# A change to a kernel

A Trainium2 kernel in raw Bass. Each change is traced through the code before it is run; then its result is given, and at the end why.

## The inputs

From the reference program:

~~~python
kernel_name = 'mk_flamingo_gated_d2_seqx_r8_f2ac7b'
~~~

The reference program's inputs, by name, type and shape:

~~~text
x: float32 [64, 128, 128]
ctx_1024: float32 [64, 77, 128]
g_xattn: float32 [2]
g_ffn: float32 [2]
L0_xattn_fm_w: float32 [8, 8]
L0_xattn_fm_b: float32 [8]
L0_xattn_fc_w: float32 [128, 256]
L0_xattn_fc_b: float32 [128]
L0_ffn_router_w: float32 [8, 128]
L0_ffn_actor_w1: float32 [50, 128]
L0_ffn_actor_b1: float32 [50]
L0_ffn_actor_w2: float32 [6, 50]
L0_ffn_actor_b2: float32 [6]
L0_ffn_gate_w: float32 [8, 336, 128]
L0_ffn_up_w: float32 [8, 336, 128]
L0_ffn_down_w: float32 [8, 128, 336]
L1_xattn_Wq: float32 [128, 128]
L1_xattn_bq: float32 [128]
L1_xattn_Wk: float32 [128, 128]
L1_xattn_bk: float32 [128]
L1_xattn_Wv: float32 [128, 128]
L1_xattn_bv: float32 [128]
L1_xattn_Wo: float32 [128, 128]
L1_xattn_bo: float32 [128]
L1_xattn_rel_key_table: float32 [257, 8]
L1_xattn_rel_value_table: float32 [257, 8]
L1_ffn_Wg: float32 [128, 8]
L1_ffn_W1: float32 [8, 128, 256]
L1_ffn_W2: float32 [8, 256, 128]
~~~

## The kernel

This version passes the check below. Parts that the changes do not touch are left out, as marked.

~~~python
from contextlib import ExitStack
import concourse.bass as bass
from concourse import mybir
F32 = mybir.dt.float32
F16 = mybir.dt.float16
BF16 = mybir.dt.bfloat16
ALU = mybir.AluOpType
ACT = mybir.ActivationFunctionType
AX_X = mybir.AxisListType.X
P = 128
D = 128
KC = 77
NH = 16
HD = D // NH
VSCALE = 1 / 8
FD = 2 * HD
# ... lines 17 to 19 left out
QC = 8
QG = P // QC
KT = KC + P - QC
# ... lines 23 to 25 left out
NE = 8
GB = 4
GT = GB * P
AH = 50
MAX_K = 6
# ... lines 31 to 33 left out
FULL = NE * (I0 // P)
HALF = P // 2
REST = I0 % P - HALF
# ... lines 37 to 42 stand in the diff
        return
    eng.wait_ge(sem, value)
def inside(n, lo, hi):
    return lo <= n < hi if isinstance(n, int) else True
def slots(eng, first, lo, hi, last, body):
    for n in range(first, lo):
# ... lines 49 to 57 left out
def layernorm_constants(nc, name, stats, mean, rstd, B, shift=None):
    with ExitStack() as ctx:
        def sb(n, w):
            return ctx.enter_context(nc.sbuf_tensor(f"{name}_{n}", [P, w], F32))
# ... lines 62 to 66 left out
            def _(act):
                act.wait_ge(step, 6)
                nc.scalar.activation(sd[:, :], var[:, :], ACT.Sqrt).then_inc(root, 1)
# ... lines 70 to 96 left out
def load_x(nc, B, x, x_all, stats):
    G = 4
    with ExitStack() as ctx:
        loaded = [ctx.enter_context(nc.semaphore(f"x_loaded{g}")) for g in range(G)]
        with nc.Block(name="load") as block:
            @block.sync
            def _(sp):
                for g in range(G):
                    own = slice(g * B // G, (g + 1) * B // G)
                    sp.dma_start(x_all[:, own, :], x[:, own, :]).then_inc(loaded[g], 16)
            @block.vector
            def _(dve):
                for g in range(G):
# ... lines 110 to 116 stand in the diff
            return ctx.enter_context(nc.sbuf_tensor("a0_" + n, s, d))
        def parts(n, s):
            return [sb(f"{n}_{k}", s, F16) for k in ("high", "low")]
        def ps(n):
            return ctx.enter_context(nc.psum_tensor("a0_" + n, [P, 512], F32))
        def sem(n):
            own_semaphores.append(nc.alloc_semaphore("a0_" + n))
            return own_semaphores[-1]
# ... lines 125 to 129 left out
        xn = [sb(f"xn{p}", [P, D]) for p in range(2)]
# ... lines 131 to 135 left out
        mixed_t = [sb(f"mixed_t{p}", [P, 2, P]) for p in range(2)]
        top = [sb(f"top{k}", [P, HQ]) for k in range(4)]
        prob = [sb(f"prob{k}", [P, HQ, KC]) for k in range(4)]
# ... lines 139 to 144 stand in the diff
        prep_ps, fin_ps = ps("prep"), ps("fin")
        weights_in, ctx_in = sem("weights_in"), [sem(f"ctx_in{p}") for p in range(2)]
        weights_ready = sem("weights_ready")
        xn_ready, xn_t, xn_copied = sem("xn_ready"), sem("xn_t"), sem("xn_copied")
# ... lines 149 to 157 left out
        LO, HI, LAST = 4, B - 4, B + 3
        WEIGHTS = [(w_rep, io["fm_w"]), (w_sign, io["fm_sign"]), (b_rep, io["fm_b"]), (b_sign, io["row_sign"]),
                   (head_mask, io["head_mask"]), (fc_b, io["fc_b"])]
        with nc.Block(name="a0") as block:
            @block.sync
            def _(sp):
# ... lines 164 to 166 left out
                def slot(n, p):
                    if inside(n, 0, B):
                        wait(sp, z_ready, n - 1)
                        sp.dma_start(xc[p][:, P:P + KC], io["ctx"][:, n, :]).then_inc(ctx_in[p], 16)
                slots(sp, 0, LO, HI, B, slot)
            @block.tensor
            def _(pe):
                def prep_turn(n, p):
                    if inside(n, 0, B):
                        pe.wait_ge(xn_ready, n + 1)
                        wait(pe, value_low, n - 1)
                        wait(pe, feat_ready, n)
                        nc.tensor.transpose(prep_ps[:, 0:P], xn[p][:, :], ident[:, :]).then_inc(xn_t, 1)
                def prep_z(n, p):
                    if inside(n, 0, B):
# ... lines 182 to 188 stand in the diff
                        mm.then_inc(z_ready, 1)
                def prep_value(n, p):
                    if inside(n, 0, B):
                        pe.wait_ge(feat_ready, min(n + 2, B) if isinstance(n, int) else n + 2)
                        for c in range(2):
                            mm = nc.tensor.transpose(prep_ps[0:KC, P * c:P * (c + 1)], feat[p][:, c, P:P + KC],
                                                     ident[:, :])
                        mm.then_inc(value_t, 1)
                def scores(n, p, c):
                    if inside(n, 0, B):
                        pe.wait_ge(kfeat_ready, 2 * n + c + 1)
                        wait(pe, shifted, 4 * n + 2 * c)
                        for r in range(2):
                            own = slice(HALF * r, HALF * (r + 1))
# ... lines 203 to 267 left out
            def _(act):
                def copy_xn(n, p):
                    if inside(n, 0, B):
                        act.wait_ge(xn_t, n + 1)
                        wait(act, z_ready, n - 1)
                        nc.scalar.activation(xc[p][:, 0:P], prep_ps[:, 0:P], ACT.Copy).then_inc(xn_copied, 1)
# ... lines 274 to 308 left out
                def normalize(n, p):
                    if inside(n, 0, B):
                        wait(act, xn_t, n - 1)
                        nc.scalar.activation(xn[p][:, :], x_all[:, n, :], ACT.Identity, bias=xn_shift[:, n, :],
                                             scale=rstd[:, n, :]).then_inc(xn_ready, 1)
                def slot(n, p):
                    o = 1 - p
                    exp(n - 1, 3)
                    copy_xn(n + 1, o)
                    normalize(n + 3, o)
# ... lines 319 to 323 left out
                    features(n + 1, o)
                    exp(n, 1)
                    high_value(n, p)
# ... lines 327 to 333 stand in the diff
                for p in range(2):
                    for k in range(2):
                        nc.gpsimd.memset(vfeat[p][k][:, :, FD:FD + 1], VSCALE * (1 - k))
                def low_prob(n):
                    if inside(n, 0, B):
                        pool.wait_ge(prob_3_whole, n + 1)
                        pool.wait_ge(prob_high, 4 * n + 4)
                        nc.gpsimd.tensor_tensor(prob_t[3][1][:, :, :], prob_3[:, :, :], prob_t[3][0][:, :, :],
                                                ALU.subtract).then_inc(prob_3_low, 1)
                def mask_keys(n, p):
                    if inside(n, 0, B):
                        pool.wait_ge(feat_ready, n + 1)
                        wait(pool, score_ready, 4 * n - 4)
                        for c in range(2):
                            nc.gpsimd.tensor_tensor(
                                kfeat[p][:, c, :, :], feat[p][:, c, P:P + KC].unsqueeze(1).broadcast_to([P, HQ, KC]),
                                own_mask[:, :].unsqueeze(2).broadcast_to([P, HQ, KC]), ALU.mult).then_inc(kfeat_ready, 1)
                def add_bias(n):
                    if inside(n, 0, B):
                        nc.gpsimd.tensor_tensor(x_all[:, n, :], x_all[:, n, :], fc_b[:, :],
                                                ALU.add).then_inc(x_biased, 1)
# ... lines 355 to 362 stand in the diff
                dve.wait_ge(weights_in, 16 * (len(WEIGHTS) + 1))
                nc.vector.tensor_tensor(
                    fm_w[:, :, :].rearrange("r c (g e) -> r (c g) e", e=HD),
                    w_rep[:, :].unsqueeze(1).broadcast_to([P, 2 * 8 * 2, HD]),
                    w_sign[:, :].unsqueeze(2).broadcast_to([P, 2 * 8 * 2, HD]), ALU.mult).then_inc(weights_ready, 1)
                nc.vector.tensor_tensor(own_mask[:, :], head_mask[:, 0:HQ], head_mask[:, HQ:2 * HQ],
                                        ALU.add).then_inc(weights_ready, 1)
                nc.vector.tensor_tensor(fm_b[:, :], b_rep[:, :], b_sign[:, :], ALU.mult).then_inc(weights_ready, 1)
                nc.vector.tensor_scalar(fc_w[:, :, :], fc_w[:, :, :], gates[:, 0:1], None,
                                        ALU.mult).then_inc(weights_ready, 1)
# ... lines 373 to 445 left out
        loaded = [ctx.enter_context(nc.semaphore(f"{name}_loaded{k}")) for k in range(len(parts))]
        high_ready = ctx.enter_context(nc.semaphore(f"{name}_high_ready"))
        stage = [ctx.enter_context(nc.sbuf_tensor(f"{name}_stage{k}", list(high.shape), F32))
                 for k, (_, high, _, _) in enumerate(parts)]
        with nc.Block(name=name) as block:
            @block.sync
            def _(sp):
                for k, (t, (src, _, _, _)) in enumerate(zip(stage, parts)):
                    sp.dma_start(t[:, :, :], src).then_inc(loaded[k], 16)
            @block.scalar
            def _(act):
                for k, (t, (_, high, _, scale)) in enumerate(zip(stage, parts)):
                    act.wait_ge(loaded[k], 16)
                    nc.scalar.activation(high, t[:, :, :], ACT.Copy, scale=scale).then_inc(high_ready, 1)
            @block.vector
            def _(dve):
                for k, (t, (_, high, low, scale)) in enumerate(zip(stage, parts)):
                    dve.wait_ge(high_ready, k + 1)
                    flat = [v.rearrange("p a b -> p (a b)") for v in (t[:, :, :], high, low)]
                    nc.vector.scalar_tensor_tensor(out=flat[2], in0=flat[0], scalar=scale, in1=flat[1],
                                                   op0=ALU.mult, op1=ALU.subtract)
def whole(t, src):
    return [(t[:, :, :], src)]
def inner_columns(t, src):
    by_expert = src[:, 0, :].rearrange("p (e i) -> p e i", e=NE)
    cuts, to = [], 0
# ... lines 472 to 475 left out
    return cuts
def inner_rows(t, src):
    s = src.rearrange("r (e c) d -> r e c d", c=C0)
    full = t[:, 0:FULL, :].rearrange("r (e k) d -> r e k d", k=2)
    half = t[:, FULL:FULL + NE // 2, :]
    cuts = [(full[0:R0, :, 0, :], s[:, :, 0, :]), (full[R0:P, :, 0, :], s[0:P - R0, :, 1, :]),
            (full[0:2 * R0 - P, :, 1, :], s[P - R0:R0, :, 1, :]), (full[2 * R0 - P:P, :, 1, :], s[0:2 * P - 2 * R0, :, 2, :])]
    for h in range(2):
        own = s[2 * P - 2 * R0:2 * P - 2 * R0 + HALF, :, 2, :].rearrange("r (e h) d -> r e h d", h=2)[:, :, h, :]
        cuts.append((half[HALF * h:HALF * (h + 1), :, :], own))
# ... lines 486 to 689 stand in the diff
            return ctx.enter_context(nc.sbuf_tensor(f"{name}_{n}", s, F32))
        probs, rank, cmp_ = sb("probs", [P, B, NE]), sb("rank", [P, B, NE]), sb("cmp", [P, B, NE])
        one, total = sb("one", [P, B]), sb("total", [P, B])
        after = sb("after", [P, NE])
        first, allowed, best = sb("first", [P, MAX_K]), sb("allowed", [P, B]), sb("best", [P, B])
        if s_dram is not None:
            by_expert, turned = sb("by_expert", [P, NE, B]), sb("turned", [P, NE * B])
            turn_ps = ctx.enter_context(nc.psum_tensor(f"{name}_turn_ps", [P, NE * B], F32))
            scores_ready, turn_ready, turn_copied, stored = (ctx.enter_context(nc.semaphore(f"{name}_{n}"))
                                                             for n in ("scores_ready", "turn", "copied", "stored"))
# ... lines 700 to 716 left out
            def _(act):
                act.wait_ge(step, 2)
                nc.scalar.activation(probs[:, :, :], probs[:, :, :], ACT.Exp).then_inc(exped, 1)
                if s_dram is not None:
                    act.wait_ge(turn_ready, 1)
                    nc.scalar.activation(turned[:, :], turn_ps[:, :], ACT.Copy).then_inc(turn_copied, 1)
            if s_dram is not None:
                @block.tensor
                def _(pe):
                    pe.wait_ge(scores_ready, 1)
                    flat = by_expert[:, :, :].rearrange("q e n -> q (e n)")
                    for c in range(NE * B // P):
                        mm = nc.tensor.transpose(turn_ps[:, P * c:P * (c + 1)], flat[:, P * c:P * (c + 1)], ident[:, :])
                    mm.then_inc(turn_ready, 1)
# ... lines 731 to 775 left out
def scored_experts(nc, name, B, x_high, x_low, x_all, s_dram, w_in, w_down, stats):
    G, M, RING, LAG, BANKS = B // GB, M0, 7, 4, 3
    with ExitStack() as ctx:
        def sb(n, s, d=F32, k=RING):
            return [ctx.enter_context(nc.sbuf_tensor(f"{name}_{n}{j}", s, d)) for j in range(k)]
        def ps(n, k):
            return [ctx.enter_context(nc.psum_tensor(f"{name}_{n}{p}", [P, GT], F32)) for p in range(k)]
        def sem(n):
            return ctx.enter_context(nc.semaphore(f"{name}_{n}"))
        act_out, hidden = sb("act_out", [P, GT]), sb("hidden", [P, GT])
        high, low = sb("high", [P, GT], F16), sb("low", [P, GT], F16)
# ... lines 787 to 789 left out
        gate_ready, up_ready, act_ready, hidden_ready = sem("gate"), sem("up"), sem("act"), sem("hidden")
        scaled, high_ready, low_ready, down_done = sem("scaled"), sem("high"), sem("low"), sem("down")
# ... lines 792 to 917 left out
def experts(nc, name, B, x_high, x_low, x_all, scores, w_in, w_down, rows, per, lag, banks, out=None, stats=None):
    G, M = B // GB, NE * per
    with ExitStack() as ctx:
        def sb(n, s, d=F32):
            return [ctx.enter_context(nc.sbuf_tensor(f"{name}_{n}{k}", s, d)) for k in range(RING)]
        def ps(n, k):
            return [ctx.enter_context(nc.psum_tensor(f"{name}_{n}{p}", [P, GT], F32)) for p in range(k)]
        def sem(n):
            return ctx.enter_context(nc.semaphore(f"{name}_{n}"))
        act_out, hidden = sb("act_out", [rows, GT]), sb("hidden", [rows, GT])
        high, low = sb("high", [rows, GT], F16), sb("low", [rows, GT], F16)
        in_ps = [ps(f"in{k}_", banks) for k in range(len(w_in))]
        y_ps = ps("y", 2)
        in_ready, act_ready, hidden_ready = sem("in_ready"), sem("act_ready"), sem("hidden_ready")
        high_ready, low_ready, down_done = sem("high_ready"), sem("low_ready"), sem("down_done")
# ... lines 933 to 1037 left out
                def _(sp):
                    def group(g):
                        sp.wait_ge(x_ready, NE * (g + 1))
                        sp.dma_start(by_group[0][:, g, :], by_group[1][:, g, :]).then_inc(x_stored, 16)
                    by_group = [t.rearrange("q (g t) d -> q g (t d)", t=GB) for t in (out, x_all[:, :, :])]
                    groups(sp, group)
                    sp.wait_ge(x_stored, 16 * G)
def relative_attention(nc, B, io, x_all, stats, mean, rstd, xn_shift, ident, gates, q_dram, r_dram):
    with ExitStack() as ctx:
        def sb(n, s, d=F32):
            return ctx.enter_context(nc.sbuf_tensor("a1_" + n, s, d))
        def parts(n, s):
            return [sb(f"{n}_{k}", s, F16) for k in ("high", "low")]
        def ps(n):
            return ctx.enter_context(nc.psum_tensor("a1_" + n, [P, 512], F32))
        def sem(n):
            return ctx.enter_context(nc.semaphore("a1_" + n))
        w_q, w_rows, w_k, w_v = (parts(n, [P, 1, D]) for n in ("w_q", "w_rows", "w_k", "w_v"))
# ... lines 1056 to 1064 left out
        w_o, w_out = sb("w_o", [P, D]), parts("w_out", [P, D])
        b_q, b_k, b_v, b_o = sb("b_q", [P, 1]), sb("b_k", [P, 1]), sb("b_v", [P, P]), sb("b_o", [P, D])
        b_rows, head_mask, high_rows = sb("b_rows", [P, D]), sb("head_mask", [P, NH]), sb("high_rows", [P, 1])
        xn = [sb(f"xn{p}", [P, D]) for p in range(2)]
        xt = [parts(f"xt{p}", [P, P]) for p in range(2)]
# ... lines 1070 to 1093 left out
        weights_in, weights_ready, bias_ready = sem("weights_in"), sem("weights_ready"), sem("bias_ready")
        w_out_high, w_out_low, table_ready = sem("w_out_high"), sem("w_out_low"), sem("table_ready")
        cleared, q_zeroed = sem("cleared"), sem("q_zeroed")
        q_out, q_in, r_out, r_in = ([sem(f"{n}{p}") for p in range(2)] for n in ("q_out", "q_in", "r_out", "r_in"))
        xn_ready, xn_t = sem("xn_ready"), sem("xn_t")
# ... lines 1099 to 1109 left out
        FIRST, LO, HI, LAST = -4, 4, B - 4, B + 4
# ... lines 1111 to 1138 left out
                def slot(n, p):
                    read_relative(n - 2, p)
                    write_queries(n + 2, p)
                    write_relative(n - 1, 1 - p)
# ... lines 1143 to 1269 left out
                def copy_xn(n, p):
                    if inside(n, 0, B):
                        act.wait_ge(xn_t, n + 1)
                        wait(act, proj_ready, n - 1)
                        nc.scalar.activation(xt[p][0][:, :], prep_ps[:, 0:P], ACT.Copy).then_inc(xt_high, 1)
# ... lines 1275 to 1294 left out
                def normalize(n, p):
                    if inside(n, 0, B):
                        wait(act, xn_t, n - 1)
                        nc.scalar.activation(xn[p][:, :], x_all[:, n, :], ACT.Identity, bias=xn_shift[:, n, :],
                                             scale=rstd[:, n, :]).then_inc(xn_ready, 1)
# ... lines 1300 to 1381 left out
                def slot(n, p):
                    o = 1 - p
                    mask_queries(n + 1, o)
                    add_relative(n - 3, o)
                    add_bias(n)
                    divide(n - 3, o)
# ... lines 1388 to 1502 left out
def flamingo_kernel(nc, io, out):
    B = io["x"].shape[1]
    with ExitStack() as ctx:
        def sb(n, s):
            return ctx.enter_context(nc.sbuf_tensor(n, s, F32))
        x_all = sb("x_all", [P, B, D])
        stats, mean, rstd = sb("stats", [P, B, 6]), sb("mean", [P, B, 1]), sb("rstd", [P, B, 1])
        xn_shift = sb("xn_shift", [P, B, 1])
        ident, gates = sb("ident", [P, P]), sb("gates", [P, 4])
        consts_in = ctx.enter_context(nc.semaphore("consts_in"))
        gates_ready = ctx.enter_context(nc.semaphore("gates_ready"))
        with nc.Block(name="consts") as block:
            @block.scalar
            def _(act):
                act.dma_start(ident[:, :], io["ident"]).then_inc(consts_in, 16)
# ... lines 1518 to 1527 stand in the diff
        with ExitStack() as layer:
            def parts(n, s):
                return [layer.enter_context(nc.sbuf_tensor(f"{n}_{k}", s, F16)) for k in ("high", "low")]
            actor = layer.enter_context(nc.sbuf_tensor("actor", [P, B // GB, GB * MAX_K], F32))
# ... lines 1532 to 1540 stand in the diff
        q_dram = [nc.dram_tensor(f"queries{p}", [QG * Q_PITCH], F16).ap() for p in range(2)]
        r_dram = [nc.dram_tensor(f"relative_values{p}", [P, D], F32).ap() for p in range(2)]
        relative_attention(nc, B, io, x_all, stats, mean, rstd, xn_shift, ident, gates, q_dram, r_dram)
        layernorm_constants(nc, "ln3", stats, mean[:, :, 0], rstd[:, :, 0], B)
        with ExitStack() as layer:
# ... lines 1546 to 1553 stand in the diff
    B = a["x"].shape[0]
    row = np.arange(P)
    tile = np.tile
    d = {}
    d["x"] = a["x"].transpose(1, 0, 2)
    d["ident"] = np.eye(P, dtype=np.float32)
    d["gates"] = tile(np.stack([a["g_xattn"][0], a["g_ffn"][0], a["g_xattn"][1], a["g_ffn"][1]])[None, :], (P, 1))
# ... lines 1561 to 1573 left out
    d["actor_b2"] = tile(a["L0_ffn_actor_b2"][None, :], (P, 1))
# ... lines 1575 to 1604 left out
    io = {k: nc.dram_tensor(f"in_{k}", v.shape, mybir.dt.from_np(v.dtype), kind="ExternalInput").ap()
          for k, v in arrays.items()}
# ... lines 1607 to 1610 left out
~~~

## The check

Each version is built for the chip and then run in the instruction-level simulator with its race detector on. The run must end, and the outputs must be finite and agree with the reference within bounds. A version can fail by a data race, a semaphore race, a deadlock, NaN or inf, wrong values, a read of memory that it has not written, or a refusal by the build. The simulator fills memory that was never written with NaN and refuses most reads of bytes that still belong to an earlier tile.

## Change 1, to the kernel above

~~~diff
--- before.py
+++ after.py
@@ -37,6 +37,8 @@
 TILES = NE + NE // 2 + 1
 I1, R1, C1 = 256, 128, 2
 WSCALE = 256.0
+ROUTER_ROW = 32
+GELU_CUBE = 0.044715
 RING = 8
 def wait(eng, sem, value):
     if isinstance(value, int) and value <= 0:
@@ -110,7 +112,7 @@
                     dve.wait_ge(loaded[g], 16)
                     for n in range(g * B // G, (g + 1) * B // G):
                         nc.vector.bn_stats(stats[:, n, :], x_all[:, n, :])
-def feature_attention(nc, B, io, x_all, stats, mean, rstd, xn_shift, ident, gates):
+def feature_attention(nc, B, io, x_all, stats, mean, rstd, xn_shift, ident, gates, weights):
     with ExitStack() as ctx:
         own_semaphores = []
         def sb(n, s, d=F32):
@@ -139,6 +141,13 @@
         prob_t = [parts(f"prob_t{k}", [KC, HQ, P]) for k in range(4)]
         prob_3 = sb("prob_3", [KC, HQ, P])
         rden = [sb(f"rden{p}", [P, NH]) for p in range(2)]
+        stage = [sb(f"stage{k}", list(high.shape)) for k, (_, high, _, _) in enumerate(weights)]
+        stage_cuts = [cut(t, src) for t, (src, _, _, cut) in zip(stage, weights)]
+        stage_in = [sem(f"stage{k}_in") for k in range(len(weights))]
+        split = [[t[:, :, :].rearrange("p a b -> p (a b)").rearrange("p (g w) -> p g w", g=B - 8) for t in (t32, high, low)]
+                 for t32, (_, high, low, _) in zip(stage, weights)]
+        piece_scaled, piece_high = sem("piece_scaled"), sem("piece_high")
+        wscale = sb("wscale", [P, 1])
         score_ps = [ps(f"score{k}") for k in range(2)]
         trans_ps = [ps(f"trans{k}") for k in range(2)]
         mix_ps = [ps(f"mix{p}") for p in range(2)]
@@ -182,7 +191,7 @@
                         pe.wait_ge(xn_copied, n + 1)
                         pe.wait_ge(ctx_in[p], (n - p) * 8 + 16)
                         if isinstance(n, int) and n == 0:
-                            pe.wait_ge(weights_ready, 5)
+                            pe.wait_ge(weights_ready, 6)
                         for c in range(2):
                             mm = nc.tensor.matmul(prep_ps[:, 256 * c:256 * c + P + KC], fm_w[:, c, :], xc[p][:, :],
                                                   start=True, stop=True)
@@ -327,7 +336,10 @@
                     high_prob(n, 0)
                     high_prob(n, 1)
                     exp(n, 2)
-                act.wait_ge(weights_ready, 5)
+                for arrived, cuts in zip(stage_in, stage_cuts):
+                    for dst, src in cuts:
+                        act.dma_start(dst, src).then_inc(arrived, 16)
+                act.wait_ge(weights_ready, 6)
                 slots(act, -3, LO, HI, LAST, slot)
             @block.gpsimd
             def _(pool):
@@ -355,8 +367,23 @@
                 def slot(n, p):
                     low_prob(n - 1)
                     mask_keys(n + 1, 1 - p)
+                    if not isinstance(n, int):
+                        split_weights(n - LO)
                     add_bias(n)
-                pool.wait_ge(weights_ready, 5)
+                def split_weights(g):
+                    for k, (t32, high, low) in enumerate(split):
+                        pool.wait_ge(stage_in[k], 16 * len(stage_cuts[k]))
+                        nc.gpsimd.tensor_tensor(t32[:, g, :], t32[:, g, :],
+                                                wscale[:, :].broadcast_to(list(t32[:, 0, :].shape)),
+                                                ALU.mult).then_inc(piece_scaled, 1)
+                    pool.wait_ge(piece_scaled, 3 * g + 3)
+                    for t32, high, low in split:
+                        nc.gpsimd.tensor_copy(high[:, g, :], t32[:, g, :]).then_inc(piece_high, 1)
+                    pool.wait_ge(piece_high, 3 * g + 3)
+                    for t32, high, low in split:
+                        nc.gpsimd.tensor_tensor(low[:, g, :], t32[:, g, :], high[:, g, :], ALU.subtract)
+                nc.gpsimd.memset(wscale[:, :], WSCALE).then_inc(weights_ready, 1)
+                pool.wait_ge(weights_ready, 6)
                 slots(pool, -1, LO, HI, LAST, slot)
             @block.vector
             def _(dve):
@@ -486,204 +513,236 @@
     for e in range(NE):
         cuts.append((t[REST * e:REST * (e + 1), M0 - 1, :], s[R0 - REST:R0, e, 2, :]))
     return cuts
-def router(nc, name, B, io, x_all, mean, rstd, ident, x_high, x_low, logits, weights, actor=None):
-    G = B // GB
+def stacked_router(nc, name, B, io, x_all, mean, rstd, ident, x_high, x_low, logits, stack, weights, actor=None):
+    G, ROWS = B // GB, P // stack
+    S, TURN, XT = G // stack, 4, 2 * stack
+    OUT = MAX_K + NE if actor else P
     with ExitStack() as ctx:
         def sb(n, s):
             return ctx.enter_context(nc.sbuf_tensor(f"{name}_{n}", s, F32))
-        def ps(n):
-            return [ctx.enter_context(nc.psum_tensor(f"{name}_{n}{p}", [P, GT], F32)) for p in range(2)]
+        def ps(n, k):
+            return [ctx.enter_context(nc.psum_tensor(f"{name}_{n}{p}", [P, GT], F32)) for p in range(k)]
         def sem(n):
             return ctx.enter_context(nc.semaphore(f"{name}_{n}"))
-        w_router = sb("w_router", [P, NE])
+        w_rows = sb("w_rows", [P, ROWS])
         xn = [sb(f"xn{p}", [P, GB, D]) for p in range(2)]
-        xt = [sb(f"xt{p}", [P, GT]) for p in range(2)]
-        turn_ps, logit_ps = ps("turn_ps"), ps("logit_ps")
-        weights_in = sem("weights_in")
-        xn_ready, turned, xt_ready = sem("xn_ready"), sem("turned"), sem("xt_ready")
+        xt = [sb(f"xt{p}", [P, GT]) for p in range(XT)]
+        rows = [sb(f"rows{p}", [P, GT]) for p in range(2)]
+        turn_ps, rows_ps, out_ps = ps("turn_ps", TURN), ps("rows_ps", 2), ps("out_ps", 2)
+        cleared, loaded = sem("cleared"), sem("loaded")
+        xn_by_dve, xn_by_pool, turned, xt_ready = sem("xn_by_dve"), sem("xn_by_pool"), sem("turned"), sem("xt_ready")
         high_ready, low_ready = sem("high_ready"), sem("low_ready")
-        logits_ready, logits_copied = sem("logits_ready"), sem("logits_copied")
-        loads = [(w_router, io[name + "_router"])]
+        rows_ps_ready, rows_ready = sem("rows_ps_ready"), sem("rows_ready")
+        out_ready, out_copied = sem("out_ready"), sem("out_copied")
+        if actor:
+            bias, tanh_scale, half = sb("bias", [P, 1]), sb("tanh_scale", [P, 1]), sb("half", [P, 1])
+            w_out, b_out = sb("w_out", [P, stack * OUT]), sb("b_out", [P, MAX_K])
+            pre = [sb(f"pre{p}", [P, GT]) for p in range(2)]
+            cube = [sb(f"cube{p}", [P, GT]) for p in range(2)]
+            pre_ready, cube_ready, tanh_ready, halved = sem("pre_ready"), sem("cube_ready"), sem("tanh_ready"), sem("halved")
+            first = ROUTER_ROW
+            pieces = [(slice(0, first), slice(0, first)), (slice(first, AH), slice(first + NE, AH + NE))]
+            loads = [(w_rows[:, first:first + NE], io[name + "_router"]), (b_out[:, :], io["actor_b2"])]
+            for own, to in pieces:
+                loads.append((w_rows[:, to], io["actor_w1"][:, own]))
+            for j in range(stack):
+                for own, to in pieces:
+                    to = slice(ROWS * j + to.start, ROWS * j + to.stop)
+                    loads.append((bias[to, :], io["actor_b1"][own, :]))
+                    loads.append((w_out[to, OUT * j:OUT * j + MAX_K], io["actor_w2"][own, :]))
+                own = slice(ROWS * j + first, ROWS * j + first + NE)
+                loads.append((w_out[own, OUT * j + MAX_K:OUT * (j + 1)], io["ident"][0:NE, 0:NE]))
+        else:
+            loads = [(w_rows[:, 0:NE], io[name + "_router"])]
         stage = [sb(f"stage{k}", list(high.shape)) for k, (_, high, _, _) in enumerate(weights)]
-        pieces = [[t[:, :, :].rearrange("p a b -> p (a b)").rearrange("p (g w) -> p g w", g=G) for t in (t32, high, low)]
-                  for t32, (_, high, low, _) in zip(stage, weights)]
+        split = [[t[:, :, :].rearrange("p a b -> p (a b)").rearrange("p (g w) -> p g w", g=G) for t in (t32, high, low)]
+                 for t32, (_, high, low, _) in zip(stage, weights)]
         stage_cuts = [cut(t, src) for t, (src, _, _, cut) in zip(stage, weights)]
         stage_in = [sem(f"stage{k}_in") for k in range(len(weights))]
         weights_high = sem("weights_high")
-        if actor:
-            w1, b1 = sb("w1", [P, AH]), sb("b1", [AH, 1])
-            w2, b2 = sb("w2", [AH, MAX_K]), sb("b2", [P, MAX_K])
-            pre = [sb(f"pre{p}", [AH, GT]) for p in range(2)]
-            cube = [sb(f"cube{p}", [AH, GT]) for p in range(2)]
-            hidden = [sb(f"hidden{p}", [AH, GT]) for p in range(2)]
-            hidden_ps, actor_ps = ps("hidden_ps"), ps("actor_ps")
-            loads += [(w1, io["actor_w1"]), (b1, io["actor_b1"]), (w2, io["actor_w2"]), (b2, io["actor_b2"])]
-            w2_halved, pre_ps_ready, pre_ready = sem("w2_halved"), sem("pre_ps_ready"), sem("pre_ready")
-            square_ready, factor_ready, cube_ready = sem("square_ready"), sem("factor_ready"), sem("cube_ready")
-            tanh_ready, hidden_ready = sem("tanh_ready"), sem("hidden_ready")
-            actor_ready, actor_copied = sem("actor_ready"), sem("actor_copied")
+        def by_pool(g):
+            return (0, 1) if g % 2 == 0 else (0, 1, 2)
         with nc.Block(name=name) as block:
             @block.sync
             def _(sp):
+                sp.wait_ge(cleared, 4 if actor else 1)
                 for t, src in loads:
-                    sp.dma_start(t[:, :], src).then_inc(weights_in, 16)
+                    sp.dma_start(t, src).then_inc(loaded, 16)
                 for arrived, cuts in zip(stage_in, stage_cuts):
                     for dst, src in cuts:
                         sp.dma_start(dst, src).then_inc(arrived, 16)
-            LO, HI, LAST = 4, G - 2, G + 3
+            @block.gpsimd
+            def _(pool):
+                nc.gpsimd.memset(w_rows[:, :], 0.0).then_inc(cleared, 1)
+                if actor:
+                    nc.gpsimd.memset(w_out[:, :], 0.0).then_inc(cleared, 1)
+                    nc.gpsimd.memset(bias[:, :], 0.0).then_inc(cleared, 1)
+                def normalize(g):
+                    if inside(g, 0, G):
+                        wait(pool, turned, g - 1)
+                        for t in by_pool(g):
+                            n = GB * g + t
+                            last = nc.gpsimd.tensor_scalar(xn[g % 2][:, t, :], x_all[:, n, :], mean[:, n, :],
+                                                           rstd[:, n, :], ALU.subtract, ALU.mult)
+                        last.then_inc(xn_by_pool, 1)
+                for g in range(G):
+                    normalize(g)
             @block.vector
             def _(dve):
-                dve.wait_ge(weights_in, 16 * len(loads))
-                if actor:
-                    nc.vector.tensor_scalar(w2[:, :], w2[:, :], 0.5, None, ALU.mult).then_inc(w2_halved, 1)
-                def normalize(g, p):
+                def normalize(g):
                     if inside(g, 0, G):
                         wait(dve, turned, g - 1)
                         for t in range(GB):
-                            n = GB * g + t
-                            last = nc.vector.tensor_scalar(xn[p][:, t, :], x_all[:, n, :], mean[:, n, :], rstd[:, n, :],
-                                                           ALU.subtract, ALU.mult)
-                        last.then_inc(xn_ready, 1)
-                def high_part(g, p):
+                            if t not in by_pool(g):
+                                n = GB * g + t
+                                last = nc.vector.tensor_scalar(xn[g % 2][:, t, :], x_all[:, n, :], mean[:, n, :],
+                                                               rstd[:, n, :], ALU.subtract, ALU.mult)
+                        last.then_inc(xn_by_dve, 1)
+                def low_part(g):
                     if inside(g, 0, G):
-                        dve.wait_ge(xt_ready, g + 1)
-                        nc.vector.tensor_copy(x_high[:, g, :], xt[p][:, :]).then_inc(high_ready, 1)
-                def square(g, p):
-                    if actor and inside(g, 0, G):
-                        dve.wait_ge(pre_ready, g + 1)
-                        wait(dve, hidden_ready, g - 1)
-                        nc.vector.tensor_tensor(cube[p][:, :], pre[p][:, :], pre[p][:, :],
-                                                ALU.mult).then_inc(square_ready, 1)
-                def gelu_factor(g, p):
-                    if actor and inside(g, 0, G):
-                        dve.wait_ge(square_ready, g + 1)
-                        nc.vector.tensor_scalar(cube[p][:, :], cube[p][:, :], 0.044715, 1.0, ALU.mult,
-                                                ALU.add).then_inc(factor_ready, 1)
-                def gelu(g, p):
-                    if actor and inside(g, 0, G):
-                        dve.wait_ge(tanh_ready, g + 1)
-                        wait(dve, actor_ready, g - 1)
-                        nc.vector.scalar_tensor_tensor(out=hidden[p][:, :], in0=cube[p][:, :], scalar=1.0,
-                                                       in1=pre[p][:, :], op0=ALU.add,
-                                                       op1=ALU.mult).then_inc(hidden_ready, 1)
-                def copy_logits(g, p):
-                    if inside(g, 0, G):
-                        dve.wait_ge(logits_ready, g + 1)
-                        nc.vector.tensor_copy(logits[:, g, :], logit_ps[p][:, 0:GB * NE]).then_inc(logits_copied, 1)
-                def copy_actor(g, p):
-                    if actor and inside(g, 0, G):
-                        dve.wait_ge(actor_ready, g + 1)
-                        nc.vector.tensor_tensor(
-                            actor[:, g, :].rearrange("q (t k) -> q t k", t=GB),
-                            actor_ps[p][:, 0:GB * MAX_K].rearrange("q (t k) -> q t k", t=GB),
-                            b2[:, :].unsqueeze(1).broadcast_to([P, GB, MAX_K]), ALU.add).then_inc(actor_copied, 1)
+                        dve.wait_ge(high_ready, g + 1)
+                        nc.vector.tensor_tensor(x_low[:, g, :], turn_ps[g % TURN][:, :], x_high[:, g, :],
+                                                ALU.subtract).then_inc(low_ready, 1)
                 def low_weights(g):
-                    if inside(g, 0, G):
+                    if weights and inside(g, 0, G):
                         dve.wait_ge(weights_high, g + 1)
-                        for t32, high, low in pieces:
+                        for t32, high, low in split:
                             nc.vector.scalar_tensor_tensor(out=low[:, g, :], in0=t32[:, g, :], scalar=WSCALE,
                                                            in1=high[:, g, :], op0=ALU.mult, op1=ALU.subtract)
-                def slot(g, p):
-                    o = 1 - p
-                    normalize(g + 2, p)
-                    high_part(g + 1, o)
-                    copy_actor(g - 3, o)
-                    gelu(g - 1, o)
-                    square(g, p)
-                    copy_logits(g, p)
-                    gelu_factor(g, p)
-                    low_weights(g - 1)
-                slots(dve, -2, LO, HI, LAST, slot)
+                def cubed(s):
+                    if actor and inside(s, 0, S):
+                        dve.wait_ge(pre_ready, s + 1)
+                        nc.vector.scalar_tensor_tensor(out=cube[s % 2][:, :], in0=cube[s % 2][:, :],
+                                                       scalar=1.0 / GELU_CUBE, in1=pre[s % 2][:, :], op0=ALU.add,
+                                                       op1=ALU.mult).then_inc(cube_ready, 1)
+                def gelu(s):
+                    if actor and inside(s, 0, S):
+                        dve.wait_ge(tanh_ready, s + 1)
+                        wait(dve, out_ready, s - 1)
+                        nc.vector.scalar_tensor_tensor(out=rows[s % 2][:, :], in0=cube[s % 2][:, :], scalar=1.0,
+                                                       in1=pre[s % 2][:, :], op0=ALU.add,
+                                                       op1=ALU.mult).then_inc(rows_ready, 1)
+                def copy_out(s):
+                    if inside(s, 0, S):
+                        dve.wait_ge(out_ready, s + 1)
+                        own = slice(stack * s, stack * (s + 1))
+                        to = logits[:, own, :].rearrange("q j (t e) -> q j t e", t=GB)
+                        if actor:
+                            by_group = out_ps[s % 2][:, 0:GB * stack * OUT].rearrange("q (t j r) -> q j t r", t=GB, j=stack)
+                            nc.vector.tensor_copy(to, by_group[:, :, :, MAX_K:OUT])
+                            nc.vector.tensor_tensor(
+                                actor[:, own, :].rearrange("q j (t k) -> q j t k", t=GB), by_group[:, :, :, 0:MAX_K],
+                                b_out[:, :].unsqueeze(1).unsqueeze(1).broadcast_to([P, stack, GB, MAX_K]),
+                                ALU.add).then_inc(out_copied, 1)
+                        else:
+                            by_group = out_ps[s % 2][:, :].rearrange("q (t j r) -> q j t r", t=GB, j=stack)
+                            nc.vector.tensor_copy(to, by_group[:, :, :, 0:NE]).then_inc(out_copied, 1)
+                if actor:
+                    nc.vector.memset(tanh_scale[:, :], GELU_CUBE * (2.0 / 3.141592653589793) ** 0.5)
+                    nc.vector.memset(half[:, :], 0.5)
+                    for j in range(stack):
+                        own = slice(ROWS * j + ROUTER_ROW, ROWS * j + ROUTER_ROW + NE)
+                        nc.vector.memset(tanh_scale[own, :], 0.0)
+                        last = nc.vector.memset(half[own, :], 1.0)
+                    last.then_inc(cleared, 1)
+                for g in range(stack):
+                    normalize(g)
+                if actor:
+                    dve.wait_ge(loaded, 16 * len(loads))
+                    dve.wait_ge(cleared, 4)
+                    nc.vector.tensor_scalar(w_out[:, :], w_out[:, :], half[:, 0:1], None, ALU.mult).then_inc(halved, 1)
+                for s in range(-1, S + 1):
+                    for j in range(stack):
+                        normalize(stack * (s + 2) + j)
+                        low_part(stack * (s + 1) + j)
+                        if j == 0:
+                            cubed(s)
+                        low_weights(stack * s + j)
+                    gelu(s)
+                    copy_out(s - 1 if actor else s)
             @block.tensor
             def _(pe):
-                pe.wait_ge(weights_in, 16 * len(loads))
+                def turn(g):
+                    if inside(g, 0, G):
+                        pe.wait_ge(xn_by_dve, g + 1)
+                        pe.wait_ge(xn_by_pool, g + 1)
+                        wait(pe, xt_ready, g - TURN + 1)
+                        wait(pe, low_ready, g - TURN + 1)
+                        for t in range(GB):
+                            mm = nc.tensor.transpose(turn_ps[g % TURN][:, P * t:P * (t + 1)], xn[g % 2][:, t, :], ident[:, :])
+                        mm.then_inc(turned, 1)
+                def project(s):
+                    if inside(s, 0, S):
+                        pe.wait_ge(xt_ready, stack * (s + 1))
+                        wait(pe, pre_ready if actor else rows_ready, s - 1)
+                        for j in range(stack):
+                            mm = nc.tensor.matmul(rows_ps[s % 2][ROWS * j:ROWS * (j + 1), :], w_rows[:, :],
+                                                  xt[(stack * s + j) % XT][:, :], start=True, stop=True)
+                        mm.then_inc(rows_ps_ready, 1)
+                def by_token(s):
+                    if inside(s, 0, S):
+                        pe.wait_ge(rows_ready, s + 1)
+                        wait(pe, out_copied, s - 1)
+                        for t in range(GB):
+                            own = rows[s % 2][:, P * t:P * (t + 1)]
+                            if actor:
+                                mm = nc.tensor.matmul(out_ps[s % 2][:, stack * OUT * t:stack * OUT * (t + 1)], own,
+                                                      w_out[:, :], start=True, stop=True)
+                            else:
+                                mm = nc.tensor.transpose(out_ps[s % 2][:, OUT * t:OUT * (t + 1)], own, ident[:, :])
+                        mm.then_inc(out_ready, 1)
+                pe.wait_ge(loaded, 16 * len(loads))
                 if actor:
-                    pe.wait_ge(w2_halved, 1)
-                def turn(g, p):
-                    if inside(g, 0, G):
-                        pe.wait_ge(xn_ready, g + 1)
-                        wait(pe, xt_ready, g - 1)
-                        for t in range(GB):
-                            mm = nc.tensor.transpose(turn_ps[p][:, P * t:P * (t + 1)], xn[p][:, t, :], ident[:, :])
-                        mm.then_inc(turned, 1)
-                def actor_hidden(g, p):
-                    if actor and inside(g, 0, G):
-                        pe.wait_ge(xt_ready, g + 1)
-                        wait(pe, pre_ready, g - 1)
-                        nc.tensor.matmul(hidden_ps[p][0:AH, :], w1[:, :], xt[p][:, :],
-                                         start=True, stop=True).then_inc(pre_ps_ready, 1)
-                def route(g, p):
-                    if inside(g, 0, G):
-                        pe.wait_ge(xt_ready, g + 1)
-                        wait(pe, logits_copied, g - 1)
-                        for t in range(GB):
-                            mm = nc.tensor.matmul(logit_ps[p][:, NE * t:NE * (t + 1)], xt[p][:, P * t:P * (t + 1)],
-                                                  w_router[:, :], start=True, stop=True)
-                        mm.then_inc(logits_ready, 1)
-                def actor_out(g, p):
-                    if actor and inside(g, 0, G):
-                        pe.wait_ge(hidden_ready, g + 1)
-                        wait(pe, actor_copied, g - 1)
-                        for t in range(GB):
-                            mm = nc.tensor.matmul(actor_ps[p][:, MAX_K * t:MAX_K * (t + 1)],
-                                                  hidden[p][:, P * t:P * (t + 1)], w2[:, :], start=True, stop=True)
-                        mm.then_inc(actor_ready, 1)
-                def slot(g, p):
-                    o = 1 - p
-                    actor_hidden(g, p)
-                    turn(g + 1, o)
-                    actor_out(g - 2, p)
-                    route(g, p)
-                slots(pe, -1, LO, HI, LAST, slot)
+                    pe.wait_ge(halved, 1)
+                for s in range(-1, S + 1):
+                    turn(stack * (s + 1))
+                    project(s)
+                    by_token(s - 1)
+                    for j in range(1, stack):
+                        turn(stack * (s + 1) + j)
             @block.scalar
             def _(act):
-                act.wait_ge(weights_in, 16 * len(loads))
-                def copy_xn(g, p):
+                def copy_xn(g):
                     if inside(g, 0, G):
                         act.wait_ge(turned, g + 1)
-                        wait(act, low_ready, g - 1)
-                        wait(act, logits_ready, g - 1)
-                        nc.scalar.activation(xt[p][:, :], turn_ps[p][:, :], ACT.Copy).then_inc(xt_ready, 1)
-                def pre_activation(g, p):
-                    if actor and inside(g, 0, G):
-                        act.wait_ge(pre_ps_ready, g + 1)
-                        wait(act, hidden_ready, g - 1)
-                        nc.scalar.activation(pre[p][:, :], hidden_ps[p][0:AH, :], ACT.Identity,
-                                             bias=b1[:, 0:1]).then_inc(pre_ready, 1)
-                def tanh(g, p):
-                    if actor and inside(g, 0, G):
-                        act.wait_ge(cube_ready, g + 1)
-                        nc.scalar.activation(cube[p][:, :], cube[p][:, :], ACT.Tanh,
-                                             scale=(2.0 / 3.141592653589793) ** 0.5).then_inc(tanh_ready, 1)
+                        wait(act, rows_ps_ready, g // stack - 1)
+                        nc.scalar.activation(xt[g % XT][:, :], turn_ps[g % TURN][:, :], ACT.Copy).then_inc(xt_ready, 1)
+                        nc.scalar.activation(x_high[:, g, :], turn_ps[g % TURN][:, :], ACT.Copy).then_inc(high_ready, 1)
+                def pre_activation(s):
+                    if actor and inside(s, 0, S):
+                        act.wait_ge(rows_ps_ready, s + 1)
+                        wait(act, rows_ready, s - 1)
+                        nc.scalar.activation(cube[s % 2][:, :], rows_ps[s % 2][:, :], ACT.Square, bias=bias[:, 0:1])
+                        nc.scalar.activation(pre[s % 2][:, :], rows_ps[s % 2][:, :], ACT.Identity,
+                                             bias=bias[:, 0:1]).then_inc(pre_ready, 1)
+                def tanh(s):
+                    if actor and inside(s, 0, S):
+                        act.wait_ge(cube_ready, s + 1)
+                        nc.scalar.activation(cube[s % 2][:, :], cube[s % 2][:, :], ACT.Tanh,
+                                             scale=tanh_scale[:, 0:1]).then_inc(tanh_ready, 1)
+                def copy_rows(s):
+                    if not actor and inside(s, 0, S):
+                        act.wait_ge(rows_ps_ready, s + 1)
+                        wait(act, out_ready, s - 1)
+                        nc.scalar.activation(rows[s % 2][:, :], rows_ps[s % 2][:, :], ACT.Copy).then_inc(rows_ready, 1)
                 def high_weights(g):
-                    if inside(g, 0, G):
-                        for arrived, cuts, (t32, high, _) in zip(stage_in, stage_cuts, pieces):
+                    if weights and inside(g, 0, G):
+                        for arrived, cuts, (t32, high, _) in zip(stage_in, stage_cuts, split):
                             act.wait_ge(arrived, 16 * len(cuts))
                             last = nc.scalar.activation(high[:, g, :], t32[:, g, :], ACT.Copy, scale=WSCALE)
                         last.then_inc(weights_high, 1)
-                def slot(g, p):
-                    o = 1 - p
-                    copy_xn(g + 1, o)
-                    pre_activation(g, p)
-                    tanh(g - 1, o)
-                    high_weights(g)
-                slots(act, -1, LO, HI, LAST, slot)
-            @block.gpsimd
-            def _(pool):
-                def low_part(g, p):
-                    if inside(g, 0, G):
-                        pool.wait_ge(high_ready, g + 1)
-                        nc.gpsimd.tensor_tensor(x_low[:, g, :], xt[p][:, :], x_high[:, g, :],
-                                                ALU.subtract).then_inc(low_ready, 1)
-                def cubed(g, p):
-                    if actor and inside(g, 0, G):
-                        pool.wait_ge(factor_ready, g + 1)
-                        nc.gpsimd.tensor_tensor(cube[p][:, :], cube[p][:, :], pre[p][:, :],
-                                                ALU.mult).then_inc(cube_ready, 1)
-                def slot(g, p):
-                    low_part(g + 1, 1 - p)
-                    cubed(g, p)
-                slots(pool, -1, LO, HI, LAST, slot)
+                if actor:
+                    act.wait_ge(cleared, 4)
+                act.wait_ge(loaded, 16 * len(loads))
+                for s in range(-1, S + 1):
+                    copy_xn(stack * (s + 1))
+                    copy_rows(s)
+                    pre_activation(s)
+                    for j in range(1, stack):
+                        copy_xn(stack * (s + 1) + j)
+                    for j in range(stack):
+                        high_weights(stack * s + j)
+                    tanh(s)
 def expert_scores(nc, name, B, io, logits, actor, scores, gate, ident=None, s_dram=None):
     with ExitStack() as ctx:
         def sb(n, s):
@@ -1518,10 +1577,6 @@
                 act.dma_start(gates[:, :], io["gates"]).then_inc(consts_in, 16)
                 act.wait_ge(consts_in, 32)
                 nc.scalar.activation(gates[:, :], gates[:, :], ACT.Tanh).then_inc(gates_ready, 1)
-        load_x(nc, B, io["x"], x_all, stats)
-        layernorm_constants(nc, "ln0", stats, mean[:, :, 0], rstd[:, :, 0], B, xn_shift[:, :, 0])
-        feature_attention(nc, B, io, x_all, stats, mean, rstd, xn_shift, ident, gates)
-        layernorm_constants(nc, "ln1", stats, mean[:, :, 0], rstd[:, :, 0], B)
         x_high = ctx.enter_context(nc.sbuf_tensor("x_high", [P, B // GB, GT], F16))
         x_low = ctx.enter_context(nc.sbuf_tensor("x_low", [P, B // GB, GT], F16))
         logits, scores = sb("logits", [P, B // GB, GB * NE]), sb("scores", [P, B, NE, 1])
@@ -1532,9 +1587,13 @@
             w_gate, w_up = parts("w_gate", [P, 1, NE * I0]), parts("w_up", [P, 1, NE * I0])
             w_down = parts("w_down", [P, M0, D])
             s_dram = nc.dram_tensor("expert_shares", [NE, B * P], F32).ap()
-            router(nc, "r0", B, io, x_all, mean, rstd, ident, x_high, x_low, logits,
-                   [(io["gate_w"], *w_gate, inner_columns), (io["up_w"], *w_up, inner_columns),
-                    (io["down_w"], *w_down, inner_rows)], actor)
+            load_x(nc, B, io["x"], x_all, stats)
+            layernorm_constants(nc, "ln0", stats, mean[:, :, 0], rstd[:, :, 0], B, xn_shift[:, :, 0])
+            feature_attention(nc, B, io, x_all, stats, mean, rstd, xn_shift, ident, gates,
+                              [(io["gate_w"], *w_gate, inner_columns), (io["up_w"], *w_up, inner_columns),
+                               (io["down_w"], *w_down, inner_rows)])
+            layernorm_constants(nc, "ln1", stats, mean[:, :, 0], rstd[:, :, 0], B)
+            stacked_router(nc, "r0", B, io, x_all, mean, rstd, ident, x_high, x_low, logits, 2, [], actor)
             expert_scores(nc, "e0", B, io, logits, actor, scores, gates[:, 1:2], ident, s_dram)
             scored_experts(nc, "f0", B, x_high, x_low, x_all, s_dram, [w_gate, w_up], w_down, stats)
         layernorm_constants(nc, "ln2", stats, mean[:, :, 0], rstd[:, :, 0], B, xn_shift[:, :, 0])
@@ -1546,8 +1605,8 @@
             def parts(n, s):
                 return [layer.enter_context(nc.sbuf_tensor(f"{n}_{k}", s, F16)) for k in ("high", "low")]
             w1, w2 = parts("w1", [P, 1, NE * I1]), parts("w2", [R1, NE * C1, D])
-            router(nc, "r1", B, io, x_all, mean, rstd, ident, x_high, x_low, logits,
-                   [(io["w1"], *w1, whole), (io["w2"], *w2, whole)])
+            stacked_router(nc, "r1", B, io, x_all, mean, rstd, ident, x_high, x_low, logits, 4,
+                           [(io["w1"], *w1, whole), (io["w2"], *w2, whole)])
             expert_scores(nc, "e1", B, io, logits, None, scores, gates[:, 3:4])
             experts(nc, "f1", B, x_high, x_low, x_all, scores, [w1], w2, R1, C1, 4, 4, out=out)
 def _layout(np, a):
~~~

### Trace

**Step 1: the hunks.**
- Constants: `ROUTER_ROW = 32` and `GELU_CUBE` are added.
- `feature_attention`: gains `weights`, three F32 `stage` tensors, `stage_in` semaphores, `split` views with `g=B - 8`, `piece_scaled`, `piece_high` and `wscale`.
- Its waits on `weights_ready` go from 5 to 6 on PE, ACT and Pool. ACT issues the stage DMAs. Pool sets `wscale` and runs `split_weights(n - LO)` inside the dynamic part of the loop.
- `router` becomes `stacked_router`: new PSUM split `turn_ps` 4, `rows_ps` 2, `out_ps` 2; Pool shares the normalization; the low part moves to DVE; `x_high` is copied by ACT; the loops are static.
- `flamingo_kernel`: `x_high`, `x_low`, `logits`, `scores`, `actor` and the layer 0 weights are allocated before `feature_attention`. `r0` gets stack 2 and no weights, `r1` stack 4 and two weights.

**Step 2: shapes of the pieces.** `turn_ps` in `expert_scores` is `[P, NE * B]` F32, and a 2 KiB bank holds 512 values, so B = 64 fits; G = 16. `inner_rows` uses P, R0, HALF and REST with eight REST pieces filling a tile. That points to REST = 16, I0 = 336, FULL = 16 and M0 = 21. Flat widths are 8·336 = 2688 and 21·128 = 2688. 2688 / 56 = 48, so the view divides. Layer 1 has 2048 / 16 = 128. The dynamic part covers n = 4..59, so g = 0..55: every piece is split once.

**Step 3: `split_weights` ordering.** At g = 0 Pool waits for each `stage_in[k]` at 16 times its cut count, the total, so no partial arrival satisfies it. Three multiplies bring `piece_scaled` to 3, and the wait is `3 * g + 3`. Three copies bring `piece_high` to 3, then the subtract runs. At g = 27 both reach 84, at g = 55 both reach 168. Slices are disjoint between trips. Each in-place product is read only after its wait, which meets the warning about Pool cores. The last `low` writes are read by experts in a later Block. ACT issues the DMAs before any wait, so Pool cannot block them. All operands are SBUF; mixed F32/F16 subtraction into F16 is an ordinary Pool elementwise form.

**Step 4: can `weights_ready` be met early?** The printed DVE lines give four increments and the passing waits imply a fifth; Pool adds the sixth. The three changed waits ask for the full total of 6. Could another wait at a partial value exist? DVE lines 373 onward are left out, so this rests on the printed lines, where none does.

**Step 5: SBUF during a0.** The printed new residents are x_high and x_low 32768, logits and scores 4096, actor 1536, weights 32256 and stage 32256. With `x_all` 32768 and small constants this is about 138 KB. The a0 tensors (`prob` 4928, `prob_t` 8192, `prob_3` 2048, `kfeat` about 4928, others) add about 35 KB. The total cannot be formed exactly, but the estimate is below the usable bytes, about 208 KiB, by a clear margin.

**Step 6: PSUM and operand rules in the router.** 4 + 2 + 2 = 8 banks, exactly the space. `project` writes partitions 0–63 and 64–127 for stack 2, and 0, 32, 64, 96 for stack 4. `start=True` clears only the quadrants written, so the stacked outputs do not disturb one another. The DVE memsets start at 32 and 96. `tanh_scale[:, :]` followed by `tanh_scale[own, :]` has no wait; is the later write ordered? The preceding output starts in quadrant 0 and this one in quadrant 1, so by the Trainium skill's Vector engine hold rule it is held until earlier instructions finish. The second pair alternates between quadrants 1 and 3 only across j, on disjoint rows.

**Step 7: who initialises the actor tables.** Pool clears `w_rows`, `w_out`, `bias`: 3. DVE's last memset makes `cleared` 4. SP waits for 4, then issues 2 + 2 + 10 = 14 loads, 224 on `loaded`. Columns 0:32, 32:40 and 40:58 are loaded, 58:64 stay zero. DVE halves `w_out` after both waits; PE waits `halved`. ACT waits on both before using `bias` and `tanh_scale`.

**Step 8: arithmetic.** `cube` = (x² + 1/c)·x, scaled by c·√(2/π): the required tanh argument. Router rows have scale 0 and half 1, so rows = (0 + 1)·logit; the identity block passes them through. Output columns for token block t are 28t + 14j + r, matching `"q (t j r) -> q j t r"`. For r1 they are 128t + 32j + r, and `0:NE` picks the logits. Three free dimensions per operand suit the three 3-D patterns of tensor_tensor.

**Step 9: r0 waits by hand.** PE: turn(0), turn(1); then turn(2), project(0) at `xt_ready` 2, turn(3). At s = 1: turn(4) needs `low_ready` 1, project(1) needs `xt_ready` 4, by_token(0) needs `rows_ready` 1, supplied by DVE gelu(0) after ACT tanh(0). Tanh(0) follows copy_xn(3), which needs only turn(3). DVE normalize(7) waits `turned` 6, reached after by_token(0); nothing in that chain needs normalize(7). At the end, by_token(7) runs at s = 8 and DVE copy_out(7) at s = 8. No cycle.

**Step 10: buffer reuse.** `turn_ps[g % 4]` is rewritten after `low_ready` g-3; low_part waited for `high_ready`, so both ACT readings precede it, and ACT and DVE never read the same bank at once. `xt[g % XT]` waits for project of g//stack - 2. `xn` waits `turned` g-1 on both writers, and PE waits for both counters. `rows_ps` waits for `pre_ready` or `rows_ready`. `pre` and `cube` wait for gelu(s-2), `rows` for by_token(s-2), `out_ps` for copy_out(s-2).

**Step 11: r1, stack 4.** DVE's prologue normalize(3) needs `turned` 2; PE is already in turn(0..3), having waited only `loaded`. At s = -1 normalize(7) needs `turned` 6: turn(5) follows project(0), which needs `xt_ready` 4, available. Low_weights(0) needs ACT's high_weights(0), behind copy_xn(7), whose turn(7) needs normalize(7) and low_part(3), both done in s = -1. Copy_out(0) needs by_token(0), behind turn(8), which needs normalize(8), already issued, and `low_ready` 5 from low_part(4), also earlier. Last trip: by_token(3) at s = 4 feeds copy_out(3) issued at s = 3. It completes.

**Step 12: weighing.** No fault follows from the printed lines. The riskiest new access is DVE's `low_part` reading `turn_ps` beside PE's rewriting of that bank; `wait(pe, low_ready, g - TURN + 1)` closes it. Residual doubt lies in unseen `weights_ready` waits, the unseen a0 tensors and how the detector treats the overlapping memsets. The forecast is a pass.

Verdict before the run: it passes the check (chance of passing: 77 in 100).

### Result

The version failed with a data race.

~~~text
RaceCondition: Single-core race (core 0)
WRITE(r0_tanh_scale) without proper synchronization with prior op WRITE(r0_tanh_scale) which is DVE instruction #1119, but this WRITE is only synchronized with DVE instructions through #1118.
Prior Instruction I-2666 : DVE Memset out=[dt.float32@r0_tanh_scale_set:[[1, 128], [1, 1]]] mode=Const constant=1024598649 
Current Instruction I-2668 : DVE Memset out=[dt.float32@r0_tanh_scale_set+32:[[1, 8], [1, 1]]] mode=Const constant=0 
~~~

## Trying a fix

The message names two DVE memsets of `r0_tanh_scale`. The prior one, DVE #1119, fills all 128 partitions; the current one writes 0 to 8 partitions from 32, which is `tanh_scale[own, :]` at j = 0. It is synchronized only through #1118. The change put nothing between them but `nc.vector.memset(half[:, :], 0.5)`. Step 6 saw the pair but relied on quadrant starts; the check accepts no such hold. `half` has the same slip: filled with 0.5, then overwritten with 1.0 at `own`. At j = 1 both pairs overlap again, from partition 96. The repair can complete both fills before the loop. One count of 2 after them covers all four overwrites; `cleared` cannot serve, since Pool also increments it.

~~~diff
--- before.py
+++ after.py
@@ -541,4 +541,5 @@
             cube = [sb(f"cube{p}", [P, GT]) for p in range(2)]
             pre_ready, cube_ready, tanh_ready, halved = sem("pre_ready"), sem("cube_ready"), sem("tanh_ready"), sem("halved")
+            filled = sem("filled")
             first = ROUTER_ROW
             pieces = [(slice(0, first), slice(0, first)), (slice(first, AH), slice(first + NE, AH + NE))]
@@ -639,6 +640,7 @@
                             nc.vector.tensor_copy(to, by_group[:, :, :, 0:NE]).then_inc(out_copied, 1)
                 if actor:
-                    nc.vector.memset(tanh_scale[:, :], GELU_CUBE * (2.0 / 3.141592653589793) ** 0.5)
-                    nc.vector.memset(half[:, :], 0.5)
+                    nc.vector.memset(tanh_scale[:, :], GELU_CUBE * (2.0 / 3.141592653589793) ** 0.5).then_inc(filled, 1)
+                    nc.vector.memset(half[:, :], 0.5).then_inc(filled, 1)
+                    dve.wait_ge(filled, 2)
                     for j in range(stack):
                         own = slice(ROWS * j + ROUTER_ROW, ROWS * j + ROUTER_ROW + NE)
~~~

Both whole-tensor memsets raise `filled` on completion, and DVE waits for 2 before either tensor is overwritten, so all four overlaps are ordered. Only DVE touches `filled`, and both increments precede its wait, so it cannot deadlock. The cost is one semaphore and no memory. The message stops at r0's start, so a later race, wrong values or a fault in r1 could still be hidden; the printed router waits give no sign of one. Chance of passing: 82 in 100.

The patched version passed the check.

The run confirms that the order from `filled` satisfies the check (no chip run was made); it did not test the two pairs apart. The patch adds the order that the message asked for, and it takes back no part of the change. "`cleared` cannot serve" is too strong: with both fills also raising it, a wait for 5 and final waits for 6 would order the pairs.

## Why change 1 failed

The deciding rule comes from the message: the check does not take the issue order of two overlapping Vector writes as synchronization, so the later one needs a wait or an explicit drain that covers the completion of the earlier one. Before the change no such tables existed: `tanh` passed its scale as a number and `w2` was multiplied by an immediate 0.5.

On the chip, the Trainium skill's Vector engine page holds an instruction whose output starts in another quadrant until all earlier Vector instructions finish. Rows 32 and 96 start quadrants 1 and 3, after fills from quadrant 0. By that rule, which the page calls a model, the chip would order these writes already.

The trace in hindsight. Step 6 went wrong. It found the pair and closed it with the hold rule. That answers whether silicon orders the writes, by a model. It does not answer whether the race detector accepts them. The assumption was that the checker credits the hold.

The printed code already showed the need. The fills carry no `then_inc`, and nothing waits before the loop over `j`. In the same change, dependent steps on one engine are given semaphores elsewhere: Pool waits on `piece_scaled` and `piece_high` between its own steps, and DVE waits for `cleared` before it reads `half`. Step 6 also asked only about `tanh_scale`; `half[:, :]` and `half[own, :]` overlap in the same way. The patched version orders both.

Step 12 named "how the detector treats the overlapping memsets" as residual doubt, yet forecast a pass. The wait orders of steps 9 and 11 hold.

To carry over. When two instructions on the Vector queue write the same bytes, such as a fill and a later overwrite of some rows, look for a wait or an explicit drain before the second write that covers the completion of the first. The quadrant hold may order them on the chip, but this race detector did not accept it as synchronization.
